# A change to a kernel

A Trainium2 kernel in raw Bass. Each change is traced through the code before it is run; then its result is given, and at the end why.

## The inputs

From the reference program:

~~~python
kernel_name = 'mk_decoder_preln_d1_seqx_r8_6cd3f8'
~~~

The reference program's inputs, by name, type and shape:

~~~text
x: float32 [8, 128, 256]
ctx_2048: float32 [8, 128, 256]
L0_attn_Wq: float32 [256, 256]
L0_attn_bq: float32 [256]
L0_attn_Wk: float32 [256, 64]
L0_attn_bk: float32 [64]
L0_attn_Wv: float32 [256, 64]
L0_attn_bv: float32 [64]
L0_attn_Wo: float32 [256, 256]
L0_attn_bo: float32 [256]
L0_ffn_gate_w: float32 [16, 256]
L0_ffn_sgate_w: float32 [1, 256]
L0_ffn_w13: float32 [16, 352, 256]
L0_ffn_w2: float32 [16, 256, 176]
L0_ffn_shared_gate_up_w: float32 [1408, 256]
L0_ffn_shared_down_w: float32 [256, 704]
~~~

## The kernel

This version passes the check below. Parts that the changes do not touch are left out, as marked.

~~~python
from contextlib import ExitStack
import numpy as np
import concourse.bass as bass
from concourse import mybir
F32 = mybir.dt.float32
F32R = mybir.dt.float32r
BF16 = mybir.dt.bfloat16
U32 = mybir.dt.uint32
U16 = mybir.dt.uint16
I32 = mybir.dt.int32
ALU = mybir.AluOpType
ACT = mybir.ActivationFunctionType
AX = mybir.AxisListType
B, T, D = 8, 128, 256
NH, DH, NG = 16, 16, 4
PAD = 32
BLK = 4
TILES = 4
STK = 64
# ... lines 20 to 23 left out
NE, HE, HS = 16, 176, 704
SC = -(-HS // 128)
# ... lines 26 to 44 left out
SCALE = DH ** -0.5
EPS = 1e-5
# ... lines 47 to 53 stand in the diff
        def sb(name, shape, dt=F32):
            return ctx.enter_context(nc.sbuf_tensor(name, shape, dt))
        def bank(name, dt=F32):
            return ctx.enter_context(nc.psum_tensor(name, [128, 2048 // mybir.dt.size(dt)], dt))
        def sem(name):
            return ctx.enter_context(nc.semaphore(name))
        base = -(-nc.sbuf_base // 32) * 32
        cursor = [base]
        def place(name, shape, dt=F32):
            n = 1
            for extent in shape[1:]:
                n *= extent
            at = cursor[0]
            cursor[0] = at + -(-n * mybir.dt.size(dt) // 32) * 32
            return nc.alloc_sbuf_tensor_at(name, shape, dt, offset=at)
        ident = place("ident", [128, 128])
# ... lines 70 to 92 left out
        neg_max = place("neg_max", [128, TILES, BLK])
# ... lines 94 to 114 left out
        after = place("after", [NE, NBLK])
# ... lines 116 to 166 left out
        cursor[0] = max(cursor[0], after_self)
        cross_at = cursor[0]
# ... lines 169 to 176 stand in the diff
        probs = place("probs", [128, TILES, BLK, 128])
        probs_t = place("probs_t", [128, TILES, BLK, 128])
        values_tc = place("values_tc", [128, BLK, 128])
# ... lines 180 to 194 left out
        ps_s = [pb[g][:, :] for g in range(TILES)]
        ps_x, ps_q, ps_o, ps_w = pb[4], pb[5], pb[6], pb[7]
# ... lines 197 to 209 left out
        x_rest = sem("x_rest")
# ... lines 211 to 218 left out
        pads_ready = sem("pads_ready")
# ... lines 220 to 224 left out
        rstd1_ready = sem("rstd1_ready")
# ... lines 226 to 239 left out
        qt_ready = sem("qt_ready")
        kt_ready = sem("kt_ready")
        scores_psum = [sem("scores_psum_s"), sem("scores_psum_c")]
        max_ready = [sem("max_ready_s"), sem("max_ready_c")]
        probs_ready = [sem("probs_ready_s"), sem("probs_ready_c")]
        probs_t_psum = [sem("probs_t_psum_s"), sem("probs_t_psum_c")]
        probs_t_ready = [[sem("probs_t_ready_s0"), sem("probs_t_ready_s1")],
# ... lines 247 to 251 left out
        attn_ready = [sem("attn_ready_s"), sem("attn_ready_c")]
        attn_t_psum = sem("attn_t_psum")
        attn_t_ready = sem("attn_t_ready")
# ... lines 255 to 258 left out
        ve_ready = [sem("ve_ready_s"), sem("ve_ready_c")]
        rstd_ready = [sem("rstd_ready_s"), sem("rstd_ready_c")]
        xn2_ready = sem("xn2_ready")
# ... lines 262 to 271 stand in the diff
        x3_ready = sem("x3_ready")
        xn3_ready = sem("xn3_ready")
# ... lines 274 to 324 left out
        SELF, CROSS = 0, 1
        @block.sync
        def _(sp):
            sp.dma_start(x[:, 0:2, 0:D], x_in[0:2].rearrange("b p d -> p b d")).then_inc(x_first, 16)
            sp.dma_start(wqkv[:, :, :], wqkv_in.rearrange("(k p) n -> p k n", p=128)).then_inc(wqkv_loaded, 16)
            sp.dma_start(rope[:, :, :], rope_in).then_inc(rope_loaded, 16)
            sp.dma_start(x[:, 2:B, 0:D], x_in[2:B].rearrange("b p d -> p b d")).then_inc(x_rest, 16)
            sp.dma_start(ctx_sb[:, :, :], ctx_in.rearrange("b p d -> p b d")).then_inc(ctx_loaded, 16)
            sp.dma_start(gate[:, :, :], gate_in.rearrange("(k p) n -> p k n", p=128)).then_inc(gate_loaded, 16)
            sp.dma_start(iota[:, :], iota_in.partition_broadcast(128)).then_inc(gate_loaded, 16)
            sp.dma_start(tri[:, :, :].bitcast(U16), tri_in).then_inc(gate_loaded, 16)
            sp.dma_start(upto[:, :], upto_in).then_inc(gate_loaded, 16)
            sp.dma_start(x[:, 0:B, D + TOPK:XW], picks_in).then_inc(gate_loaded, 16)
            sp.dma_start(dump[:, :], dump_in).then_inc(gate_loaded, 16)
            sp.dma_start(sw_raw[:, :], shared_in[0]).then_inc(sw_loaded, 16)
# ... lines 340 to 345 stand in the diff
                sp.dma_start(sw_raw[:, :], shared_in[c]).then_inc(sw_loaded, 16)
                if c == 1:
                    sp.dma_start(x_slots[EMPTY:EMPTY + 128, :], zero_b[:, :].bitcast(F32)).then_inc(rows_zeroed, 16)
                for e in range(NZERO * (c - 1), NZERO * c):
                    if e < NE:
# ... lines 351 to 356 stand in the diff
            def load_rows(n):
                if n >= RB:
                    sp.wait_ge(xbt_psum, n - RB + 1)
                    sp.wait_ge(ids_ready, n - RB + 1)
                row = sp.value_load(table[0:1, NBLK + n:NBLK + n + 1], min_val=0, max_val=EMPTY)
                sp.dma_start(xb[:, n % RB, :], x_slots[bass.ds(row, 128), :]).then_inc(xb_loaded[n % RB], 16)
            def load_down(n):
                if n >= RB:
                    sp.wait_ge(yb_psum, n - RB + 1)
                e = sp.value_load(table[0:1, n:n + 1], min_val=0, max_val=NE - 1)
                sp.dma_start(w2[:, n % RB, :, :].rearrange("p k d -> p (k d)"),
                             w2_in[bass.ds(e, 1)].rearrange("e p k d -> p (e k d)")).then_inc(w2_loaded[n % RB], 16)
            sp.wait_ge(x3_ready, B)
            sp.wait_ge(table_ready, 3)
            for n in range(RB - 1):
                load_down(n)
            sp.wait_ge(scattered, 16 * TOPK * B)
# ... lines 374 to 390 left out
        def _(pool):
# ... lines 392 to 395 left out
            pool.memset(v_pad[:, :, :], 1.0).then_inc(pads_ready, 1)
            pool.wait_ge(pads_ready, 4)
            pool.wait_ge(var1_ready, 1)
            pool.tensor_tensor(rstd1[:, 0:2], ve1[:, 0:2], expo[:, 0:2], ALU.pow).then_inc(rstd1_ready, 1)
            pool.wait_ge(ident_loaded, 16)
            pool.tensor_copy(ident_b[:, :], ident[:, :]).then_inc(ident_b_ready, 1)
            def turn(f):
# ... lines 403 to 410 left out
                if not isinstance(f, int) or f:
                    pool.wait_ge(qk_low, 2 * f)
                pool.tensor_tensor(qk[:, :], turned[:, :], swapped[:, :], ALU.add).then_inc(qk_ready, 1)
# ... lines 414 to 420 stand in the diff
            pool.wait_ge(wo_loaded, 32)
            for b in range(B):
# ... lines 423 to 429 stand in the diff
                                   ).then_inc(rstd_ready[kind], 1)
            def pad_context(c):
                if not isinstance(c, int) or c:
                    pool.wait_ge(values_psum[CROSS], 2 * c)
# ... lines 434 to 453 stand in the diff
                pool.wait_ge(swh_ready, c + 1)
                pool.tensor_tensor(sw_l[:, bass.ds(c, 1), :].rearrange("p c n -> p (c n)"), sw_raw[:, :],
                                   sw_h[:, bass.ds(c, 1), :].rearrange("p c n -> p (c n)").bitcast(F32), ALU.subtract
                                   ).then_inc(swl_ready, 1)
            def keep_rows(b):
                pool.wait_ge(xn3_ready, b + 1)
                pool.tensor_copy(x[:, bass.ds(b, 1), 0:D].rearrange("p b d -> p (b d)"), xn3[:, :]).then_inc(xn3_kept, 1)
            def scatter(b):
                for k in range(TOPK):
# ... lines 463 to 503 stand in the diff
            inverse_deviation(CROSS, B - 1)
            keep_rows(B - 1)
            scatter(5)
            scatter(6)
# ... lines 508 to 518 left out
        def _(act):
            act.dma_start(ident[:, :], ident_in).then_inc(ident_loaded, 16)
            act.dma_start(bqkv[:, :], bqkv_in.partition_broadcast(128)).then_inc(rope_loaded, 16)
            act.dma_start(masks[:, :, :].bitcast(U16), masks_in).then_inc(masks_loaded, 16)
            act.dma_start(bo[:, :], bo_in.partition_broadcast(128)).then_inc(wo_loaded, 16)
            act.dma_start(wo[:, :, :], wo_in.rearrange("(k p) n -> p k n", p=128)).then_inc(wo_loaded, 16)
            def front_a(f):
                act.wait_ge(xt1_psum, f + 1)
                act.activation(xt1[:, :, :], ps_w[:, 0:KC * 128].rearrange("p (k n) -> p k n", k=KC), ACT.Copy
                               ).then_inc(xt1_ready, 1)
            def front_c(f, u):
                act.wait_ge(q_psum, 2 * f + u + 1)
                act.activation(qt[:, u, :, :], ps_q[:, :].rearrange("p (j n) -> p j n", j=BLK), ACT.Copy, scale=SCALE
                               ).then_inc(qt_ready, 1)
            def cross_q(c, u):
# ... lines 534 to 550 stand in the diff
                               ).then_inc(probs_t_ready[kind][g // 2], 1)
            def take_values(kind, b):
                act.wait_ge(values_psum[kind], 2 * b + 2)
                act.activation((values_t if kind == SELF else values_tc)[:, :, :],
                               ps_o[:, :].rearrange("p (j n) -> p j n", j=BLK), ACT.Copy).then_inc(values_taken[kind], 1)
            def take_attn_t(b):
                act.wait_ge(attn_t_psum, b + 1)
                act.activation(attn_t[:, :, :], ps_x[:, 0:KC * 128].rearrange("p (k n) -> p k n", k=KC), ACT.Copy
                               ).then_inc(attn_t_ready, 1)
            def take_xth(b, source):
                act.wait_ge(xt3_psum, b + 1)
                act.activation(xth[:, :, bass.ds(b * T, T)],
                               source[:, 0:KC * 128].rearrange("p (k n) -> p k n", k=KC), ACT.Copy
                               ).then_inc(xth_ready, 1)
            def route_exps(i):
                bs = LOTS[i]
                act.wait_ge(shifted_ready, i + 1)
                act.activation(ex[:, bs, :], ex[:, bs, :], ACT.Exp).then_inc(exps_ready, 1)
                act.activation(ex_g[:, bs], logits_of(i)[:, :, NE], ACT.Exp, scale=-1.0).then_inc(exps_ready, 1)
            def iteration(t, cross_on, tail_on, lot=None):
# ... lines 571 to 601 stand in the diff
            front_c(0, 0)
            front_c(0, 1)
# ... lines 604 to 614 left out
            def high_hidden(n):
# ... lines 616 to 618 left out
                act.activation(hid_h[:, n % 2, :], hid[:, n % 2, :], ACT.Copy).then_inc(hidh_ready, 1)
            def take_y(half):
                act.wait_ge(down_done, (half + 1) * SC)
# ... lines 622 to 632 stand in the diff
            gate(0)
            take_values(CROSS, B - 1)
# ... lines 635 to 680 left out
        def _(dve):
# ... lines 682 to 688 left out
            def first_norms(bs):
                done = bs.start
                for b in range(bs.start, bs.stop):
                    dve.bn_stats(stat1[:, b, :], x[:, b, 0:D]).then_inc(stats1_ready, 1)
                for b in range(bs.start, bs.stop):
                    dve.wait_ge(stats1_ready, done + b + 1)
                    dve.bn_aggr(mv1[:, b, :], stat1[:, b, :]).then_inc(stats1_ready, 1)
                dve.wait_ge(stats1_ready, 2 * bs.stop)
                dve.tensor_scalar(ve1[:, bs], mv1[:, bs, 1], EPS, None, ALU.add).then_inc(var1_ready, 1)
            def front_n(f):
                if not isinstance(f, int) or f:
                    dve.wait_ge(xt1_psum, f)
                dve.tensor_scalar(xn1[:, :], one(x[:, :, 0:D], f), mv1[:, bass.ds(f, 1), 0], rstd1[:, bass.ds(f, 1)], ALU.subtract, ALU.mult).then_inc(xn1_ready, 1)
            def front_r(f):
                dve.wait_ge(qkv_psum, f + 1)
                dve.tensor_tensor(qkv[:, :], ps_w[:, 0:QKV], bqkv[:, :], ALU.add).then_inc(qkv_ready, 1)
# ... lines 705 to 709 left out
            def front_p(f):
                queries, keys, q_parts, k_parts = stacks()
                dve.wait_ge(qk_ready, f + 1)
                dve.tensor_copy(q_parts[:, :, 0:2, :], queries.unsqueeze(2).broadcast_to([128, NH, 2, DH])
                                ).then_inc(qk_high, 1)
                dve.tensor_copy(k_parts[:, :, 0:3:2, :], keys.unsqueeze(2).broadcast_to([128, NG, 2, DH])
                                ).then_inc(qk_high, 1)
            def front_l(f):
                queries, keys, q_parts, k_parts = stacks()
# ... lines 719 to 723 left out
            def front_v(f):
                if not isinstance(f, int) or f:
                    dve.wait_ge(values_psum[SELF], 2 * f)
                dve.tensor_copy(v_pad[:, :, 0:DH], qkv[:, ROT:QKV].rearrange("p (g d) -> p g d", g=NG)
                                ).then_inc(v_ready, 1)
# ... lines 729 to 739 stand in the diff
                                ).then_inc(probs_t_ready[kind][g // 2], 1)
            def normalise(kind, b, inverse, result):
                dve.wait_ge(rows_psum[kind], b + 1)
                heads = ps_o[:, :].rearrange("p (h c) -> p h c", h=NH)
                dve.reciprocal(inverse[:, :], heads[:, :, DH]).then_inc(inv_ready[kind], 1)
                dve.wait_ge(inv_ready[kind], b + 1)
                if kind == SELF:
                    heads = heads.rearrange("p (j g) c -> p j g c", j=BLK)
                    dve.tensor_tensor(result[:, :].rearrange("p (g j d) -> p j g d", g=NG, j=BLK), heads[:, :, :, 0:DH],
                                      inverse[:, :].rearrange("p (j g) -> p j g", j=BLK).unsqueeze(3).broadcast_to([128, BLK, NG, DH]),
                                      ALU.mult).then_inc(attn_ready[kind], 1)
                else:
                    dve.tensor_tensor(result[:, :].rearrange("p (h d) -> p h d", h=NH), heads[:, :, 0:DH],
                                      inverse[:, :].unsqueeze(2).broadcast_to([128, NH, DH]), ALU.mult
                                      ).then_inc(attn_ready[kind], 1)
            def carry_wait(i):
                dve.memset(spare[:, i:i + 1], 0.0)
            def statistics(kind, b):
                rows_ready = (x2_ready, x3_ready)[kind]
                dve.wait_ge(rows_ready, b + 1)
                carry_wait(2 * kind)
                dve.bn_stats(stat2[:, kind, :], one(x2, b)).then_inc(stat_ready[kind], 1)
                dve.wait_ge(stat_ready[kind], b + 1)
                carry_wait(2 * kind + 1)
                dve.bn_aggr(mv2[:, kind, :], stat2[:, kind, :]).then_inc(mv_ready[kind], 1)
                dve.wait_ge(mv_ready[kind], b + 1)
                dve.tensor_scalar(ve2[:, kind:kind + 1], mv2[:, kind, 1:2], EPS, None, ALU.add
                                  ).then_inc(ve_ready[kind], 1)
            def cross_rows(b):
                normalise(CROSS, b, inv_c, attn_c)
                dve.wait_ge(attn_ready[CROSS], b + 1)
                dve.tensor_tensor(one(x2, b), attn_c[:, :], one(x2, b), ALU.add).then_inc(x3_ready, 1)
            def third_norm(b):
                dve.wait_ge(rstd_ready[CROSS], b + 1)
                dve.tensor_scalar(xn3[:, :], one(x2, b), mv2[:, CROSS, 0:1], rstd2[:, CROSS:CROSS + 1],
                                  ALU.subtract, ALU.mult).then_inc(xn3_ready, 1)
            def second_norm(b):
                dve.wait_ge(rstd_ready[SELF], b + 1)
                dve.tensor_scalar(xn2[:, :], one(x2, b), mv2[:, SELF, 0:1], rstd2[:, SELF:SELF + 1],
                                  ALU.subtract, ALU.mult).then_inc(xn2_ready, 1)
            def stack_queries(b):
# ... lines 781 to 790 stand in the diff
                cols = bass.ds(b * T, T)
                dve.tensor_tensor(xtl[:, :, cols], source[:, 0:KC * 128].rearrange("p (k n) -> p k n", k=KC),
                                  xth[:, :, cols].bitcast(F32), ALU.subtract).then_inc(xtl_ready, 1)
# ... lines 794 to 801 left out
            def route_top(i):
# ... lines 803 to 805 left out
                dve.tensor_reduce(ex_sum[:, bs], ex[:, bs, :], AX.X, ALU.add).then_inc(chain1, 1)
# ... lines 807 to 827 left out
            def route_slots(i):
# ... lines 829 to 834 left out
                link(dve.tensor_reduce(slot_s[:, bs, :], picked[:, 0:nb, :, :], AX.X, ALU.add))
                dve.scalar_tensor_tensor(slots[:, TOPK * bs.start:TOPK * bs.stop].rearrange("p (b k) -> p b k", k=TOPK),
                                         top_f[:, bs, 0:TOPK], float(REGION), slot_s[:, bs, :], ALU.mult, ALU.add
# ... lines 838 to 871 stand in the diff
                    route_top(lot)
                normalise(SELF, t, inv, attn)
                if cross_on:
                    take_probs_t(CROSS, t - 1, 0)
                if not last:
                    front_k(t + 1)
                if cross_on:
# ... lines 879 to 900 stand in the diff
            front_n(0)
            dve.wait_ge(rope_loaded, 32)
            front_r(0)
            dve.wait_ge(pads_ready, 4)
            front_p(0)
            front_l(0)
            front_v(0)
# ... lines 908 to 914 stand in the diff
            dve.tensor_tensor(gate_l[:, :, :], gate[:, :, :], gate_h[:, :, :].bitcast(F32), ALU.subtract
                              ).then_inc(gate_l_ready, 1)
            iteration(1, True, False)
            dve.wait_ge(rstd1_ready, 3)
# ... lines 919 to 960 left out
            def finish(half):
                dve.wait_ge(down_done, (half + 1) * SC)
# ... lines 963 to 971 left out
            second_norm(B - 1)
            stack_queries(B - 1)
            cross_rows(B - 2)
# ... lines 975 to 982 stand in the diff
            route_top(1)
# ... lines 984 to 1067 left out
        def _(pe):
            def front_a(f):
                pe.wait_ge(xn1_ready, f + 1)
                if not isinstance(f, int) or f >= 2:
                    pe.wait_ge(x2_ready, f - 1)
                for k in range(KC):
                    ins = pe.transpose(ps_w[:, 128 * k:128 * k + 128], xn1[:, 128 * k:128 * k + 128], ident[:, :])
                ins.then_inc(xt1_psum, 1)
            def front_b(f):
                pe.wait_ge(xt1_ready, f + 1)
                for k in range(KC):
                    ins = pe.matmul(ps_w[:, 0:QKV], xt1[:, k, :], wqkv[:, k, :], start=k == 0, stop=k == KC - 1)
                ins.then_inc(qkv_psum, 1)
            def stacked(parts, first):
                return parts[:, first:first + 2, :].rearrange("p h s -> p (h s)").bitcast(F32)
            def front_c(f, u):
# ... lines 1084 to 1086 left out
                elif not isinstance(f, int) or f >= 2:
                    pe.wait_ge(qtc_ready, 2 * (f - 1))
                for j in range(BLK):
                    first = 2 * BLK * u + 2 * j
# ... lines 1091 to 1096 left out
            def scores(kind, b, u):
                queries = qt if kind == SELF else qtc
                for g in (2 * u, 2 * u + 1):
                    pe.matmul(ps_s[g], ident_b[:, :], masks[:, kind, :], start=True, stop=False)
                for j in range(BLK):
                    for g in (2 * u, 2 * u + 1):
                        rows = slice(STK * (g % 2), STK * (g % 2) + STK)
                        keys = kt[rows, u, :] if kind == SELF else ktc[rows, u, j, :]
                        ins = pe.matmul(ps_s[g][:, 128 * j:128 * j + 128], queries[rows, u, j, :], keys,
# ... lines 1106 to 1117 stand in the diff
                for g in (2 * u, 2 * u + 1):
                    out_rows = slice(PAD * g, PAD * g + PAD)
                    if kind == SELF:
# ... lines 1121 to 1133 left out
            def turn_attn(b):
                pe.wait_ge(attn_ready[SELF], b + 1)
# ... lines 1136 to 1138 left out
            def project(b):
                pe.wait_ge(attn_t_ready, b + 1)
                if isinstance(b, int) and b == B - 1:
                    pe.wait_ge(x2_ready, b)
                else:
                    pe.wait_ge(kt_ready, b + 2)
# ... lines 1145 to 1161 stand in the diff
                    pe.wait_ge(qtc_ready, 2 * c + 1)
                else:
                    pe.wait_ge(qt_ready, 2 * (min(c, B - 2) + 2 if isinstance(c, int) else c + 2))
                for j in range(BLK):
                    first = BLK * j + 2 * u
                    ins = pe.transpose(ps_q[:, 128 * j:128 * j + 128], stacked(qc_stk, first), ident[:, :])
                ins.then_inc(qc_psum, 1)
# ... lines 1169 to 1182 left out
            def logits(i):
                pe.wait_ge(gate_l_ready, 1)
                bs = LOTS[i]
                pe.wait_ge(xtl_ready, bs.stop)
                for b in range(bs.start, bs.stop):
                    at = LOGITS_AT[i] + NG2 * (b - bs.start)
                    cols = slice(T * b, T * b + T)
                    ins = three(ps_r[i][:, at:at + NG2],
                                [(xth[:, k, cols], gate_h[:, k, :]) for k in range(KC)],
                                [(xtl[:, k, cols], gate_l[:, k, :]) for k in range(KC)], True, True)
                ins.then_inc(logits_psum, 1)
            def ranks(i):
# ... lines 1195 to 1201 left out
                for b in range(bs.stop - 1):
                    later = max(b + 1, bs.start)
                    n = bs.stop - later
                    ins = pe.matmul(ps_r[i][:, at + NE * (later - bs.start):at + NE * nb].rearrange("p (b e) -> p b e", e=NE),
                                    tri[:, 1, :], mask[:, b, :].unsqueeze(1).broadcast_to([128, n, NE]),
                                    start=False, stop=b == bs.stop - 2)
                ins.then_inc(rank_psum, 1)
# ... lines 1209 to 1273 stand in the diff
                                    start=b == 0, stop=b == B - 1)
                ins.then_inc(counts_psum, 1)
# ... lines 1276 to 1301 left out
            pe.wait_ge(pads_ready, 4)
# ... lines 1303 to 1308 left out
            front_c(0, 1)
            keep_clock(WARM[3])
            pe.wait_ge(ident_b_ready, 1)
# ... lines 1312 to 1318 stand in the diff
            iteration(B - 2, True, True, 0)
            iteration(B - 1, True, True)
# ... lines 1321 to 1328 left out
            def turn_rows(half, pair):
                m = 2 * half + pair
                pe.wait_ge(yt_ready, 2 * half + 2)
                for i in range(2):
                    for k in range(KC):
                        at = T * (2 * pair + i)
                        ins = pe.transpose(ps_rows[pair][:, D * i + 128 * k:D * i + 128 * k + 128], y_t[:, k, at:at + T],
                                           ident[:, :])
# ... lines 1337 to 1354 stand in the diff
            rows_of(1)
            ranks(1)
            turn_values(CROSS, B - 1)
            rows_of(2)
            pe.wait_ge(attn_ready[CROSS], B)
# ... lines 1360 to 1446 left out
def bf16_bits(table):
    return (table.astype(np.float32).view(np.uint32) >> 16).astype(np.uint16)
def lay_out(inputs):
# ... lines 1450 to 1455 stand in the diff
    got["bqkv_in"] = np.concatenate([a["L0_attn_bq"][columns], a["L0_attn_bk"], a["L0_attn_bv"]])
    got["wo_in"] = a["L0_attn_Wo"]
    got["bo_in"] = a["L0_attn_bo"]
# ... lines 1459 to 1463 left out
    got["rope_in"] = np.stack([np.tile(np.concatenate([cos, cos], 1), (1, heads)),
                               np.tile(np.concatenate([-sin, sin], 1), (1, heads))], axis=1).astype(f)
    i, j = np.arange(T)[:, None], np.arange(T)[None, :]
    seen = [(i >= j) & ((j >= i - 64) | (j < 4)), i >= j]
    got["masks_in"] = np.stack([np.tile(np.where(s, 0.0, MASKED), (1, BLK)) for s in seen], axis=1)
# ... lines 1469 to 1485 left out
    got["upto_in"] = np.concatenate([e[:, None] <= e[None, :], np.ones((NE, 128)), np.tile(n, (NE, 1))], axis=1).astype(f)
# ... lines 1487 to 1502 left out
    decoder_layer(nc, out=out, **args)
    r = run_bass_kernel_spmd(nc, [{f"{k}_dram": v for k, v in arrays.items()}], core_ids=[0])
    return r.results[0]["out_dram"]
~~~

## The check

Each version is built for the chip and then run in the instruction-level simulator with its race detector on. The run must end, and the outputs must be finite and agree with the reference within bounds. A version can fail by a data race, a semaphore race, a deadlock, NaN or inf, wrong values, a read of memory that it has not written, or a refusal by the build. The simulator fills memory that was never written with NaN and refuses most reads of bytes that still belong to an earlier tile.

## Change 1, to the kernel above

~~~diff
--- before.py
+++ after.py
@@ -47,7 +47,7 @@
 MASKED = -1e30
 LATER = (slice(2, 4), slice(4, B))
 WARM = (13, 3, 22, 3)
-def decoder_layer(nc, x_in, ctx_in, wqkv_in, bqkv_in, wo_in, bo_in, rope_in, masks_in, gate_in,
+def decoder_layer(nc, x_in, ctx_in, ctxt_in, wqkv_in, bqkv_in, wo_in, bo_in, rope_in, masks_in, gate_in,
                   w13_in, w2_in, shared_in, ident_in, iota_in, tri_in, upto_in, table_in, picks_in, dump_in, packs_in, out):
     ctx = ExitStack()
     with ctx:
@@ -169,8 +169,7 @@
         ctx_sb = place("ctx_sb", [128, B, D])
         xn2 = place("xn2", [128, D])
         qc_stk = place("qc_stk", [128, NH, STK], F32R)
-        ctx_rows = place("ctx_rows", [128, D])
-        c_stk = place("c_stk", [128, NH, STK], F32R)
+        ctxt = place("ctxt", [128, 2, BLK, 128])
         c_pad = place("c_pad", [128, BLK, TILES, PAD])
         qtc = place("qtc", [128, 2, BLK, 128], F32R)
         ktc = place("ktc", [128, 2, BLK, 128], F32R)
@@ -262,10 +261,8 @@
         xn2_high = sem("xn2_high")
         xn2_low = sem("xn2_low")
         c_pad_ready = sem("c_pad_ready")
-        ctx_rows_ready = sem("ctx_rows_ready")
-        ctx_high = sem("ctx_high")
-        ctx_low = sem("ctx_low")
-        ct_psum = sem("ct_psum")
+        ctxt_loaded = sem("ctxt_loaded")
+        ktc_high = sem("ktc_high")
         ktc_ready = sem("ktc_ready")
         qc_psum = sem("qc_psum")
         qtc_ready = sem("qtc_ready")
@@ -340,6 +337,13 @@
             for i in range(4):
                 es = slice(4 * i, 4 * i + 4)
                 sp.dma_start(w13[:, es, :, :], w13_in[:, es, :, :]).then_inc(w13_loaded, 16)
+            def load_keys(c):
+                if c:
+                    sp.wait_ge(ktc_ready, 2 * c)
+                sp.dma_start(ctxt[:, :, :, :].rearrange("p u j n -> p (u j n)"), ctxt_in[c]).then_inc(ctxt_loaded, 16)
+            load_keys(0)
+            load_keys(1)
+            load_keys(2)
             sp.wait_ge(zeros_ready, 1)
             for c in range(1, SC):
                 sp.wait_ge(swl_ready, c)
@@ -351,6 +355,7 @@
                         sp.dma_start(x_slots[REGION * e:REGION * e + REGION, :].rearrange("(p r) d -> p r d", p=128),
                                      zero_b[:, :].bitcast(F32).unsqueeze(1).broadcast_to([128, REGION // 128, XW])
                                      ).then_inc(rows_zeroed, 16)
+                load_keys(c + 2)
             sp.wait_ge(swl_ready, SC)
             sp.dma_start(ends[:, :, :, :], table_in).then_inc(table_loaded, 16)
             sp.dma_start(packs[:, :], packs_in).then_inc(table_loaded, 16)
@@ -414,7 +419,6 @@
             pool.wait_ge(rope_loaded, 32)
             turn(0)
             pool.memset(qc_stk[:, :, :].bitcast(F32), 0.0).then_inc(pads_ready, 1)
-            pool.memset(c_stk[:, :, :].bitcast(F32), 0.0).then_inc(pads_ready, 1)
             pool.memset(c_pad[:, :, :, :], 1.0).then_inc(pads_ready, 1)
             pool.wait_ge(x_first, 16)
             pool.wait_ge(x_rest, 16)
@@ -423,7 +427,7 @@
                 ins = pool.tensor_tensor(x2[:, b, :], x[:, b, 0:D], bo[:, :], ALU.add)
             ins.then_inc(xb_ready, 1)
             pool.wait_ge(ctx_loaded, 16)
-            pool.wait_ge(pads_ready, 7)
+            pool.wait_ge(pads_ready, 6)
             def inverse_deviation(kind, b):
                 pool.wait_ge(ve_ready[kind], b + 1)
                 pool.tensor_tensor(rstd2[:, kind:kind + 1], ve2[:, kind:kind + 1], expo[:, 0:1], ALU.pow
@@ -434,20 +438,18 @@
                 pool.tensor_copy(c_pad[:, :, :, 0:DH],
                                  ctx_sb[:, bass.ds(c, 1), :].rearrange("p b (j g d) -> p (b j) g d", j=BLK, g=TILES)
                                  ).then_inc(c_pad_ready, 1)
-            def stack_context(c):
-                first = isinstance(c, int) and c == 0
-                source = ctx_sb[:, bass.ds(c, 1), :]
-                parts = c_stk[:, :, :].rearrange("p h (s d) -> p h s d", d=DH)
-                if not first:
-                    pool.wait_ge(ct_psum, 2 * c)
-                    pool.wait_ge(ctx_low, c)
-                pool.tensor_copy(parts[:, :, 0:3:2, :], source.rearrange("p b (h d) -> p (b h) d", h=NH)
-                                 .unsqueeze(2).broadcast_to([128, NH, 2, DH])).then_inc(ctx_high, 1)
-                pool.tensor_copy(ctx_rows[:, :], source.rearrange("p b d -> p (b d)")).then_inc(ctx_rows_ready, 1)
-                pool.wait_ge(ctx_high, c + 1)
-                pool.wait_ge(ctx_rows_ready, c + 1)
-                pool.tensor_tensor(parts[:, :, 1, :], ctx_rows[:, :].rearrange("p (h d) -> p h d", h=NH),
-                                   parts[:, :, 0, :].bitcast(F32), ALU.subtract).then_inc(ctx_low, 1)
+            def split_keys(c):
+                pool.wait_ge(ctxt_loaded, 16 * c + 16)
+                if not isinstance(c, int) or c:
+                    pool.wait_ge(scores_psum[CROSS], 4 * c)
+                if not isinstance(c, int) or c:
+                    pad_context(c - 1)
+                pool.tensor_copy(ktc[:, :, :, :], ctxt[:, :, :, :]).then_inc(ktc_high, 1)
+                pool.wait_ge(ktc_high, c + 1)
+                for low in (slice(PAD, STK), slice(STK + PAD, 2 * STK)):
+                    pool.tensor_tensor(ktc[low, :, :, :], ctxt[low, :, :, :], ktc[low, :, :, :].bitcast(F32), ALU.subtract
+                                       ).then_inc(ktc_ready, 1)
+                pool.wait_ge(ktc_ready, 2 * c + 2)
             def split_shared(c):
                 pool.wait_ge(sw_loaded, 16 * c + 16)
                 pool.tensor_copy(sw_h[:, bass.ds(c, 1), :].rearrange("p c n -> p (c n)"), sw_raw[:, :]).then_inc(swh_ready, 1)
@@ -463,41 +465,39 @@
                     pool.indirect_dma_start(x_slots[:, :], bass.IndirectOffsetOnAxis(slots[:, TOPK * b + k:TOPK * b + k + 1], 0),
                                             x[:, b, :], None).then_inc(scattered, 16)
             def iteration(t, cross_on, tail_on):
-                if cross_on:
-                    pad_context(t - 1)
+                if tail_on:
+                    split_shared(t - 2)
                 turn(t + 1)
                 if tail_on:
                     inverse_deviation(CROSS, t - 2)
-                stack_context(t)
-                if not tail_on:
+                else:
                     pool.wait_ge(var1_ready, 2 + t)
                     pool.tensor_tensor(rstd1[:, LATER[t]], ve1[:, LATER[t]], expo[:, LATER[t]], ALU.pow
                                        ).then_inc(rstd1_ready, 1)
+                split_keys(t)
                 if tail_on:
                     keep_rows(t - 2)
-                    split_shared(t - 2)
                 inverse_deviation(SELF, t)
             iteration(0, False, False)
             iteration(1, True, False)
             with pool.Fori(2, B - 1) as t:
                 iteration(t, True, True)
-            pad_context(B - 2)
+            split_shared(SC - 1)
+            inverse_deviation(CROSS, B - 3)
+            split_keys(B - 1)
+            keep_rows(B - 3)
+            inverse_deviation(SELF, B - 1)
             pool.wait_ge(rows_zeroed, 16 * (NE + 1))
             pool.wait_ge(gate_loaded, 96)
             pool.wait_ge(xn3_kept, LOT)
             pool.wait_ge(slots_ready, 1)
             scatter(0)
-            inverse_deviation(CROSS, B - 3)
-            stack_context(B - 1)
-            keep_rows(B - 3)
+            pad_context(B - 1)
             scatter(1)
-            inverse_deviation(SELF, B - 1)
-            pad_context(B - 1)
-            scatter(2)
             inverse_deviation(CROSS, B - 2)
             keep_rows(B - 2)
+            scatter(2)
             scatter(3)
-            split_shared(SC - 1)
             pool.wait_ge(xn3_kept, B - 1)
             pool.wait_ge(slots_ready, 2)
             scatter(4)
@@ -534,17 +534,12 @@
                 act.wait_ge(qc_psum, 2 * c + u + 1)
                 act.activation(qtc[:, u, :, :], ps_q[:, :].rearrange("p (j n) -> p j n", j=BLK), ACT.Copy, scale=SCALE
                                ).then_inc(qtc_ready, 1)
-            def cross_k(c, u):
-                act.wait_ge(ct_psum, 2 * c + u + 1)
-                act.activation(ktc[:, u, :, :], ps_x[:, :].rearrange("p (j n) -> p j n", j=BLK), ACT.Copy
-                               ).then_inc(ktc_ready, 1)
-            def exps(kind, b, u):
-                for g in (2 * u, 2 * u + 1):
-                    act.wait_ge(max_ready[kind], 4 * b + g + 1)
-                    for j in range(BLK):
-                        ins = act.activation(probs[:, g, j, :], ps_s[g][:, 128 * j:128 * j + 128], ACT.Exp,
-                                             bias=neg_max[:, g, j:j + 1])
-                    ins.then_inc(probs_ready[kind], 1)
+            def exps(kind, b, g):
+                act.wait_ge(max_ready[kind], 4 * b + g + 1)
+                for j in range(BLK):
+                    ins = act.activation(probs[:, g, j, :], ps_s[g][:, 128 * j:128 * j + 128], ACT.Exp,
+                                         bias=neg_max[:, g, j:j + 1])
+                ins.then_inc(probs_ready[kind], 1)
             def take_probs_t(kind, b, g):
                 act.wait_ge(probs_t_psum[kind], 4 * b + g + 1)
                 act.activation(probs_t[:, g, :, :], ps_s[g].rearrange("p (j n) -> p j n", j=BLK), ACT.Copy
@@ -571,31 +566,33 @@
                 last = isinstance(t, int) and t == B - 1
                 if tail_on:
                     take_values(CROSS, t - 2)
+                if not last:
+                    front_a(t + 1)
+                for g in range(TILES):
+                    exps(SELF, t, g)
                 if lot is not None:
                     route_exps(lot)
-                exps(SELF, t, 0)
-                if not last:
-                    front_a(t + 1)
-                if cross_on:
-                    cross_k(t - 1, 0)
+                if cross_on:
                     cross_q(t - 1, 0)
-                exps(SELF, t, 1)
-                if cross_on:
-                    cross_k(t - 1, 1)
+                take_probs_t(SELF, t, 2)
+                take_probs_t(SELF, t, 3)
+                if cross_on:
                     cross_q(t - 1, 1)
-                take_probs_t(SELF, t, 2)
+                    exps(CROSS, t - 1, 0)
                 take_values(SELF, t)
                 if cross_on:
-                    exps(CROSS, t - 1, 0)
+                    exps(CROSS, t - 1, 1)
                 if tail_on:
                     take_xth(t - 2, ps_x)
                 if cross_on:
-                    exps(CROSS, t - 1, 1)
-                take_attn_t(t)
+                    exps(CROSS, t - 1, 2)
+                    exps(CROSS, t - 1, 3)
                 if not last:
                     front_c(t + 1, 0)
+                take_attn_t(t)
                 if cross_on:
                     take_probs_t(CROSS, t - 1, 2)
+                    take_probs_t(CROSS, t - 1, 3)
                 if not last:
                     front_c(t + 1, 1)
             front_a(0)
@@ -622,11 +619,12 @@
                 act.activation(y_t[:, 0, :], ps_y[0][:, :], ACT.Copy).then_inc(yt_ready, 1)
             take_values(CROSS, B - 2)
             for u in range(2):
-                cross_k(B - 1, u)
                 cross_q(B - 1, u)
-            take_xth(B - 2, ps_x)
             exps(CROSS, B - 1, 0)
             exps(CROSS, B - 1, 1)
+            take_xth(B - 2, ps_x)
+            exps(CROSS, B - 1, 2)
+            exps(CROSS, B - 1, 3)
             route_exps(1)
             take_probs_t(CROSS, B - 1, 1)
             take_probs_t(CROSS, B - 1, 2)
@@ -729,11 +727,10 @@
             def front_k(f):
                 dve.wait_ge(k_psum, f + 1)
                 dve.tensor_copy(kt[:, :, :], ps_w[:, 0:256].rearrange("p (u n) -> p u n", u=2)).then_inc(kt_ready, 1)
-            def row_max(kind, b, u):
-                for g in (2 * u, 2 * u + 1):
-                    dve.wait_ge(scores_psum[kind], 4 * b + g + 1)
-                    dve.tensor_reduce(neg_max[:, g, :], ps_s[g].rearrange("p (j n) -> p j n", j=BLK), AX.X, ALU.max,
-                                      negate=True).then_inc(max_ready[kind], 1)
+            def row_max(kind, b, g):
+                dve.wait_ge(scores_psum[kind], 4 * b + g + 1)
+                dve.tensor_reduce(neg_max[:, g, :], ps_s[g].rearrange("p (j n) -> p j n", j=BLK), AX.X, ALU.max,
+                                  negate=True).then_inc(max_ready[kind], 1)
             def take_probs_t(kind, b, g):
                 dve.wait_ge(probs_t_psum[kind], 4 * b + g + 1)
                 dve.tensor_copy(probs_t[:, g, :, :], ps_s[g].rearrange("p (j n) -> p j n", j=BLK)
@@ -781,10 +778,10 @@
                 queries = xn2[:, :].rearrange("p (h d) -> p h d", h=NH)
                 parts = qc_stk[:, :, :].rearrange("p h (s d) -> p h s d", d=DH)
                 dve.wait_ge(xn2_ready, b + 1)
-                dve.tensor_copy(parts[:, :, 0:2, :], queries.unsqueeze(2).broadcast_to([128, NH, 2, DH])
+                dve.tensor_copy(parts[:, :, 0:3:2, :], queries.unsqueeze(2).broadcast_to([128, NH, 2, DH])
                                 ).then_inc(xn2_high, 1)
                 dve.wait_ge(xn2_high, b + 1)
-                dve.tensor_tensor(parts[:, :, 2, :], queries, parts[:, :, 0, :].bitcast(F32), ALU.subtract
+                dve.tensor_tensor(parts[:, :, 1, :], queries, parts[:, :, 0, :].bitcast(F32), ALU.subtract
                                   ).then_inc(xn2_low, 1)
             def take_xtl(b, source):
                 dve.wait_ge(xth_ready, b + 1)
@@ -838,34 +835,38 @@
                                          ).then_inc(slots_ready, 1)
             def iteration(t, cross_on, tail_on, lot=None):
                 last = isinstance(t, int) and t == B - 1
+                if cross_on:
+                    second_norm(t - 1)
+                    stack_queries(t - 1)
+                for g in range(TILES):
+                    row_max(SELF, t, g)
                 if last:
                     route_slots(0)
-                if cross_on:
-                    second_norm(t - 1)
                 if lot is not None:
                     route_shift(lot)
-                row_max(SELF, t, 0)
-                if cross_on:
-                    stack_queries(t - 1)
-                row_max(SELF, t, 1)
+                if not last:
+                    front_r(t + 1)
+                if not tail_on:
+                    dve.wait_ge(x_rest, 16)
+                    first_norms(LATER[t])
+                take_probs_t(SELF, t, 0)
+                take_probs_t(SELF, t, 1)
                 if tail_on:
                     cross_rows(t - 2)
-                take_probs_t(SELF, t, 0)
+                    statistics(CROSS, t - 2)
+                if cross_on:
+                    row_max(CROSS, t - 1, 0)
+                    row_max(CROSS, t - 1, 1)
                 if not last:
-                    front_r(t + 1)
-                take_probs_t(SELF, t, 1)
-                if tail_on:
-                    statistics(CROSS, t - 2)
-                take_probs_t(SELF, t, 3)
-                if cross_on:
-                    row_max(CROSS, t - 1, 0)
+                    front_p(t + 1)
                 if tail_on:
                     third_norm(t - 2)
+                if cross_on:
+                    row_max(CROSS, t - 1, 2)
                 if not last:
-                    front_p(t + 1)
                     front_l(t + 1)
                 if cross_on:
-                    row_max(CROSS, t - 1, 1)
+                    row_max(CROSS, t - 1, 3)
                 if tail_on:
                     take_xtl(t - 2, ps_x)
                 if lot is not None:
@@ -879,22 +880,17 @@
                     take_probs_t(CROSS, t - 1, 1)
                 if not last:
                     front_v(t + 1)
-                if cross_on:
-                    take_probs_t(CROSS, t - 1, 3)
                 if lot is not None:
                     route_pick(lot)
-                if not tail_on:
-                    dve.wait_ge(x_rest, 16)
-                    first_norms(LATER[t])
+                if isinstance(t, int) and t < B - 2:
+                    dve.wait_ge(rstd1_ready, 2)
+                if not isinstance(t, int) or t < B - 2:
+                    front_n(t + 2)
                 dve.wait_ge(wo_psum, t + 1)
                 if isinstance(t, int):
                     dve.wait_ge(xb_ready, 1)
                 dve.tensor_tensor(one(x2, t), ps_w[:, 0:D], one(x2, t), ALU.add).then_inc(x2_ready, 1)
                 statistics(SELF, t)
-                if isinstance(t, int) and t < B - 2:
-                    dve.wait_ge(rstd1_ready, 2)
-                if not isinstance(t, int) or t < B - 2:
-                    front_n(t + 2)
             dve.wait_ge(x_first, 16)
             first_norms(slice(0, 2))
             dve.wait_ge(rstd1_ready, 1)
@@ -908,7 +904,7 @@
             front_k(0)
             front_n(1)
             iteration(0, False, False)
-            dve.wait_ge(pads_ready, 7)
+            dve.wait_ge(pads_ready, 6)
             dve.wait_ge(gate_loaded, 96)
             dve.tensor_copy(gate_h[:, :, :], gate[:, :, :]).then_inc(gate_h_ready, 1)
             dve.wait_ge(gate_h_ready, 1)
@@ -975,8 +971,10 @@
             statistics(CROSS, B - 2)
             third_norm(B - 2)
             row_max(CROSS, B - 1, 0)
+            row_max(CROSS, B - 1, 1)
             take_xtl(B - 2, ps_x)
-            row_max(CROSS, B - 1, 1)
+            row_max(CROSS, B - 1, 2)
+            row_max(CROSS, B - 1, 3)
             route_shift(1)
             take_probs_t(CROSS, B - 1, 0)
             take_probs_t(CROSS, B - 1, 3)
@@ -1106,12 +1104,11 @@
                                         start=False, stop=j == BLK - 1)
                         if j == BLK - 1:
                             ins.then_inc(scores_psum[kind], 1)
-            def transpose_probs(kind, b, u):
-                for g in (2 * u, 2 * u + 1):
-                    pe.wait_ge(probs_ready[kind], 4 * b + g + 1)
-                    for j in range(BLK):
-                        ins = pe.transpose(ps_s[g][:, 128 * j:128 * j + 128], probs[:, g, j, :], ident[:, :])
-                    ins.then_inc(probs_t_psum[kind], 1)
+            def transpose_probs(kind, b, g):
+                pe.wait_ge(probs_ready[kind], 4 * b + g + 1)
+                for j in range(BLK):
+                    ins = pe.transpose(ps_s[g][:, 128 * j:128 * j + 128], probs[:, g, j, :], ident[:, :])
+                ins.then_inc(probs_t_psum[kind], 1)
             def values(kind, b, u):
                 pe.wait_ge(probs_t_ready[kind][u], 2 * b + 2)
                 pe.wait_ge(v_ready if kind == SELF else c_pad_ready, b + 1)
@@ -1145,17 +1142,6 @@
                 for k in range(KC):
                     ins = pe.matmul(ps_w[:, 0:D], attn_t[:, k, :], wo[:, k, :], start=k == 0, stop=k == KC - 1)
                 ins.then_inc(wo_psum, 1)
-            def cross_keys(c, u):
-                pe.wait_ge(ctx_high, c + 1)
-                pe.wait_ge(ctx_low, c + 1)
-                if u:
-                    pe.wait_ge(ktc_ready, 2 * c + 1)
-                else:
-                    pe.wait_ge(attn_t_ready, c + 1)
-                for j in range(BLK):
-                    first = BLK * j + 2 * u
-                    ins = pe.transpose(ps_x[:, 128 * j:128 * j + 128], stacked(c_stk, first), ident[:, :])
-                ins.then_inc(ct_psum, 1)
             def cross_queries(c, u):
                 pe.wait_ge(xn2_low, c + 1)
                 if u:
@@ -1209,65 +1195,66 @@
             def iteration(t, cross_on, tail_on, lot=None):
                 c = t - 1
                 last = isinstance(t, int) and t == B - 1
-                if lot is not None:
-                    logits(lot)
                 pe.wait_ge(qt_ready, 2 * t + 1)
                 pe.wait_ge(kt_ready, t + 1)
                 scores(SELF, t, 0)
+                if not last:
+                    front_a(t + 1)
+                pe.wait_ge(qt_ready, 2 * t + 2)
+                scores(SELF, t, 1)
+                if lot is not None:
+                    logits(lot)
+                if not last:
+                    front_b(t + 1)
+                transpose_probs(SELF, t, 0)
+                transpose_probs(SELF, t, 1)
+                if cross_on:
+                    cross_queries(c, 0)
                 if tail_on:
                     turn_values(CROSS, t - 2)
-                pe.wait_ge(qt_ready, 2 * t + 2)
-                scores(SELF, t, 1)
-                if not last:
-                    front_a(t + 1)
+                transpose_probs(SELF, t, 2)
+                transpose_probs(SELF, t, 3)
+                if cross_on:
+                    pe.wait_ge(ktc_ready, 2 * t)
+                    pe.wait_ge(qtc_ready, 2 * t - 1)
+                    pe.wait_ge(probs_t_ready[SELF][0], 2 * t + 2)
+                    scores(CROSS, c, 0)
+                    cross_queries(c, 1)
+                if tail_on:
+                    pe.wait_ge(attn_ready[CROSS], t - 1)
+                values(SELF, t, 0)
+                values(SELF, t, 1)
+                if cross_on:
+                    pe.wait_ge(qtc_ready, 2 * t)
+                    scores(CROSS, c, 1)
                 if lot is not None:
                     pe.wait_ge(exps_ready, 2 * lot + 2)
                 if last:
                     pe.wait_ge(slots_ready, 1)
-                if cross_on:
-                    cross_keys(c, 0)
-                    cross_queries(c, 0)
-                transpose_probs(SELF, t, 0)
-                if not last:
-                    front_b(t + 1)
-                if cross_on:
-                    cross_keys(c, 1)
-                    cross_queries(c, 1)
-                transpose_probs(SELF, t, 1)
-                if cross_on:
-                    pe.wait_ge(qtc_ready, 2 * t - 1)
-                    pe.wait_ge(ktc_ready, 2 * t - 1)
-                    pe.wait_ge(probs_t_ready[SELF][0], 2 * t + 2)
-                    scores(CROSS, c, 0)
-                if tail_on:
-                    pe.wait_ge(attn_ready[CROSS], t - 1)
-                values(SELF, t, 0)
-                values(SELF, t, 1)
-                if cross_on:
-                    pe.wait_ge(qtc_ready, 2 * t)
-                    pe.wait_ge(ktc_ready, 2 * t)
-                if cross_on:
-                    scores(CROSS, c, 1)
                 if tail_on:
                     third_norm(t - 2, ps_x)
+                if cross_on:
+                    transpose_probs(CROSS, c, 0)
                 turn_values(SELF, t)
+                if cross_on:
+                    transpose_probs(CROSS, c, 1)
                 if not last:
                     front_c(t + 1, 0)
                 if cross_on:
-                    transpose_probs(CROSS, c, 0)
+                    transpose_probs(CROSS, c, 2)
                 if tail_on:
                     pe.wait_ge(xtl_ready, t - 1)
                 turn_attn(t)
                 if cross_on:
-                    transpose_probs(CROSS, c, 1)
+                    transpose_probs(CROSS, c, 3)
+                if not last:
+                    front_c(t + 1, 1)
                 project(t)
+                if cross_on:
+                    values(CROSS, c, 0)
+                    values(CROSS, c, 1)
                 if lot is not None:
                     ranks(lot)
-                if not last:
-                    front_c(t + 1, 1)
-                if cross_on:
-                    values(CROSS, c, 0)
-                    values(CROSS, c, 1)
             def count_experts():
                 for b in range(B):
                     ins = pe.matmul(ps_t[0:NE, COUNTS_AT:COUNTS_AT + 1], mask[:, b, :], tri[:, 1, 0:1],
@@ -1312,7 +1299,7 @@
             pe.wait_ge(masks_loaded, 16)
             pe.wait_ge(wo_loaded, 32)
             iteration(0, False, False)
-            pe.wait_ge(pads_ready, 7)
+            pe.wait_ge(pads_ready, 6)
             iteration(1, True, False)
             with pe.Fori(2, B - 2) as t:
                 iteration(t, True, True)
@@ -1337,18 +1324,17 @@
                 ins.then_inc(rows_turned, 1)
             turn_values(CROSS, B - 2)
             for u in range(2):
-                cross_keys(B - 1, u)
                 cross_queries(B - 1, u)
+            pe.wait_ge(ktc_ready, 2 * B)
             scores(CROSS, B - 1, 0)
             pe.wait_ge(qtc_ready, 2 * B)
-            pe.wait_ge(ktc_ready, 2 * B)
             third_norm(B - 2, ps_x)
             scores(CROSS, B - 1, 1)
             pe.wait_ge(x2_ready, B)
             logits(1)
             rows_of(0)
-            transpose_probs(CROSS, B - 1, 0)
-            transpose_probs(CROSS, B - 1, 1)
+            for g in range(TILES):
+                transpose_probs(CROSS, B - 1, g)
             pe.wait_ge(attn_ready[CROSS], B - 1)
             values(CROSS, B - 1, 0)
             values(CROSS, B - 1, 1)
@@ -1450,6 +1436,9 @@
     a = {k: np.asarray(v) for k, v in inputs.items()}
     f = np.float32
     got = {"x_in": a["x"], "ctx_in": a["ctx_2048"]}
+    keys = a["ctx_2048"].reshape(B, T, BLK, 2, 2, DH).transpose(0, 4, 5, 3, 2, 1)
+    keys = np.stack([keys, keys, keys, np.zeros_like(keys)], axis=2)
+    got["ctxt_in"] = keys.reshape(B, 128, 2 * BLK * 128)
     heads = np.arange(NH).reshape(2, 2, BLK).transpose(0, 2, 1).reshape(-1)
     columns = (heads[:, None] * DH + np.arange(DH)).reshape(-1)
     got["wqkv_in"] = np.concatenate([a["L0_attn_Wq"][:, columns], a["L0_attn_Wk"], a["L0_attn_Wv"]], axis=1)
~~~

### Trace

1. Hunks in order.
 - Signature gains `ctxt_in`. `ctx_rows` and `c_stk` go and `ctxt` [128,2,4,128] comes. Four semaphores go; `ctxt_loaded` and `ktc_high` come.
 - SP gains `load_keys`.
 - Pool loses one memset (7 becomes 6) and `stack_context`, gains `split_keys`, and reorders `split_shared`, `keep_rows`, scatters and pads.
 - ACT loses `cross_k`; `exps` becomes per tile; `front_a`, `front_c` and `take_probs_t` move.
 - DVE: per-tile `row_max`, query parts 0:3:2 and 1, moved `first_norms` and `front_n`.
 - PE loses `cross_keys`; per-tile `transpose_probs`; `logits`, `ranks`, `front_a`, `front_c` move; new `ktc_ready` waits.
 - Host builds `ctxt_in`.

2. Space and names. Removed: 1024 + 4096 bytes. Added: 2·4·128·4 = 4096. The region shrinks by 1024. `ctxt` is written by the DMA, then read by Pool behind `ctxt_loaded`. How `args` is formed is left out.

3. Is the host layout right? The old transpose took heads `first = BLK*j + 2*u` and the next one, with rows (head, part, d). The reshape gives (B,T,j,u,i,d); the transpose gives (B,i,d,u,j,T); stacking at axis 2 gives (B,i,s,d,u,j,T). Row = 64i + 16s + d, and columns are (u,j,T). `scores` reads `ktc[rows, u, j, :]` with rows 64·(g%2). The layouts agree.

4. Are the split products right? `ktc` first receives high everywhere. Rows 32:64 and 96:128 then receive `ctxt - high`: part 2 becomes low and part 3 is 0 − 0. Keys are (high, high, low, 0). Queries are now high in 0 and 2, low in 1. Products: hh, lh, hl. Part 3 of the queries is zero from the memset. Leaving either side unchanged would have broken this; both moved.

5. Can the `ctxt` load overtake Pool's reads? `load_keys(c)` waits `ktc_ready` ≥ 2c. For c=1 that is 2, both subtractions of split 0; for c=7 it is 14. The copy is finished too, because `ktc_high` is awaited before the subtractions. Only one load is in flight, so `16*c+16` cannot be met by two DMAs' partial increments. The partition slices start at 32 and 96 and both in0 and in1 start there. Each Pool core reads partitions it owns, and `ktc_high` is awaited besides.

6. Can SP and Pool block each other? SC = 6, so the loop issues keys 3..7 after 0, 1, 2. Pool t=2: `split_shared(0)` needs `sw_loaded` 16, already issued. SP c=1 needs `ktc_ready` 4 (passed in t=1) and `swl_ready` 1, then key 3 waits 6, from `split_keys(2)`. Pool t=3: `split_shared(1)` needs 32, issued before key 3. Pool t=6: `split_shared(4)` needs 80, behind key 5 (`ktc_ready` 10, from t=4). The tail `split_shared(5)` needs c=5's load, behind key 6 (12, from t=5); key 7 waits 14, from t=6. No cycle. The zeroing DMAs of that loop are therefore issued before Pool's `rows_zeroed` wait.

7. Is `ktc` overwritten while PE reads it? `split_keys(c)` waits `scores_psum[CROSS]` ≥ 4c, all four tiles of c−1. PE reads after `ktc_ready` ≥ 2t with c=t−1; in the tail ≥ 2B. `split_keys(1)` waits 4, met by PE iteration 1, which needs only split 0.

8. Does `pad_context(c-1)` come in time? PE iteration t ends with `values(CROSS,t-1)` needing `c_pad_ready` t; `split_keys(t)` provides it after the cross scores. It waits `values_psum[CROSS]` 2(t−1), from the end of iteration t−1. Pads 0..6 come this way and 7 explicitly.

9. Cycle search over iteration t. ACT `cross_q(t-1,0)` needs PE's query transpose, after SELF transposes 0,1 only. PE `scores(CROSS,c,0)` needs DVE's SELF copies 0,1, which precede `cross_rows`. ACT copies SELF 2,3 before `cross_q(…,1)`, in PE's order. DVE `row_max(CROSS,…,0/1)` needs only u=0 scores. `front_p(t+1)` needs `turn(t+1)`, which Pool runs before the wait in `split_keys(t)`. `third_norm(t-2)` needs the pow, also before that wait. `take_xtl` needs ACT `take_xth`, after `exps(CROSS,1)`; PE transposes xn3 before the CROSS transposes. ACT `front_c(t+1,0)` needs PE's transpose, after CROSS transposes 0,1; PE `turn_attn` follows. No instruction waits backwards.

10. Banks. `front_a(t+1)` writes `ps_w` early: `x2_ready` ≥ t covers the last projection's read, and at t=0 `kt_ready` ≥ 1 covers `front_k(0)`. `project` waits `kt_ready` b+2. In `front_c(·,1)` before `project`, lines 1084 to 1086 and 1091 to 1096 are left out. Formerly `project(t)`, with its `kt_ready` wait, sat between the two calls, so the key transposes must finish in the first call.
 `ps_s[0..1]`: cross scores wait `probs_t_ready[SELF][0]` 2t+2; [2..3] follow `values(SELF,t,1)`. This also protects `neg_max` and `probs`.
 `ps_x`: the removed `attn_t_ready` wait of `cross_keys` is replaced by `project(t-1)`'s own wait earlier on PE, whose queue runs matmuls in order by the Trainium skill's TensorE page. `turn_attn` still waits `xtl_ready`.

11. Routing. The waits on `exps_ready` and `slots_ready` formerly stood before `cross_keys` and `cross_queries`; now `cross_queries` passes earlier. Does a logit bank become `ps_q`? The definition of `ps_r` is left out. Waits now stand before `third_norm(..., ps_x)`, consistent with `ps_x`; no printed line shows an overwrite. `logits(0)` in t=6 needs `xtl_ready` of four batches, given by t=5.

12. DVE and Pool reuse. `front_n(t+2)` waits `xt1_psum` t+2, so `xn1` is free; `rstd1_ready` 2 covers batches 2,3 at t=0,1, with `first_norms` issued before it and Pool's pow before `split_keys`. `qc_stk` is rewritten in t after DVE saw `scores_psum` of u=1, issued after both query transposes. For Pool's read, `xn3` is protected because `keep_rows(b-1)` precedes the pow for b in Pool order, through the tail: 5, 6, 7. `stat2`, `ve2` and `rstd2` reuse stays behind the rstd waits.

13. Tail. Both query transposes precede scores; the second waits `qtc_ready` 2c+1, covering u=0. `third_norm(B-2)` depends on DVE's call before its `row_max`. Scatters 0..3 follow `xn3_kept` LOT, 4 follows B−1. The earlier `swl_ready` 6 releases `ends` sooner; its placement is left out.

14. Forecast: no fault found on the printed lines. The riskiest new access is the single `ctxt` buffer with `ktc` rewritten in place, closed by `sp.wait_ge(ktc_ready, 2 * c)` and `pool.wait_ge(scores_psum[CROSS], 4 * c)`. The remaining risk lies in the unseen `ps_r` and `ends` placements. The version should pass.

Verdict before the run: it passes the check (chance of passing: 82 in 100).

### Result

The version passed the check.

## Why change 1 passed

A near version failed with a data race:

~~~text
RaceCondition: Serialization hazard (Pool instruction with Q7 core 0 reading SBUF partitions 32-47 then Pool instruction with Q7 core 2 reading SBUF partitions 32-47): the earlier instruction is Pool instruction #33 and engine Pool is only synchronized with Pool instructions through #32 when the current instruction issues; two Q7 cores both reading, or both writing, the same 16 SBUF partitions at the same time can corrupt data and hang the Pool engine (seen on trn2 hardware). Make the Pool engine wait for the earlier instruction's completion before it issues the current one.
Earlier instruction:
[cut]
~~~

From that version to this one:

~~~diff
--- before.py
+++ after.py
@@ -443,4 +443,6 @@
                 if not isinstance(c, int) or c:
                     pool.wait_ge(scores_psum[CROSS], 4 * c)
+                if not isinstance(c, int) or c:
+                    pad_context(c - 1)
                 pool.tensor_copy(ktc[:, :, :, :], ctxt[:, :, :, :]).then_inc(ktc_high, 1)
                 pool.wait_ge(ktc_high, c + 1)
@@ -448,4 +450,5 @@
                     pool.tensor_tensor(ktc[low, :, :, :], ctxt[low, :, :, :], ktc[low, :, :, :].bitcast(F32), ALU.subtract
                                        ).then_inc(ktc_ready, 1)
+                pool.wait_ge(ktc_ready, 2 * c + 2)
             def split_shared(c):
                 pool.wait_ge(sw_loaded, 16 * c + 16)
@@ -472,6 +475,4 @@
                     pool.tensor_tensor(rstd1[:, LATER[t]], ve1[:, LATER[t]], expo[:, LATER[t]], ALU.pow
                                        ).then_inc(rstd1_ready, 1)
-                if cross_on:
-                    pad_context(t - 1)
                 split_keys(t)
                 if tail_on:
@@ -482,5 +483,9 @@
             with pool.Fori(2, B - 1) as t:
                 iteration(t, True, True)
-            pad_context(B - 2)
+            split_shared(SC - 1)
+            inverse_deviation(CROSS, B - 3)
+            split_keys(B - 1)
+            keep_rows(B - 3)
+            inverse_deviation(SELF, B - 1)
             pool.wait_ge(rows_zeroed, 16 * (NE + 1))
             pool.wait_ge(gate_loaded, 96)
@@ -488,15 +493,10 @@
             pool.wait_ge(slots_ready, 1)
             scatter(0)
-            inverse_deviation(CROSS, B - 3)
-            split_keys(B - 1)
-            keep_rows(B - 3)
-            inverse_deviation(SELF, B - 1)
+            pad_context(B - 1)
             scatter(1)
-            pad_context(B - 1)
-            scatter(2)
             inverse_deviation(CROSS, B - 2)
             keep_rows(B - 2)
+            scatter(2)
             scatter(3)
-            split_shared(SC - 1)
             pool.wait_ge(xn3_kept, B - 1)
             pool.wait_ge(slots_ready, 2)
~~~

The easiest place to break is the end of `split_keys`. Its subtractions use `ktc[low, :, :, :]` with starts 32 and 96. Q7 cores are counted from the operand's start, so core 0 reads partitions 32-47 in the first and 96-111 in the second. A Pool instruction starting at partition 0 reads those same groups with cores 2 and 6.

The Trainium skill's GPSIMD page says consecutive Pool instructions are no barrier between the cores. The rule on two cores touching the same 16 partitions comes from the message.

On entry, `pool.wait_ge(ktc_high, c + 1)` separates the full copy from the first subtraction. The two subtractions touch disjoint partitions. On exit, `pool.wait_ge(ktc_ready, 2 * c + 2)` waits for both.

The near version lacked that exit wait. Its message, core 0 then core 2 on 32-47, fits the first subtraction followed by a partition-0 instruction; likely the `ALU.pow` in `inverse_deviation(SELF, 0)` after `split_keys(0)`, since the pair's text is cut. The waits on `ve_ready` or `xn3_ready` there do not wait for Pool's own subtractions. The passing version has the exit wait. Neither version was run on a chip here.

The trace in hindsight. The forecast was right, but no step gave the reason that mattered most. Step 5 is false in "Each Pool core reads partitions it owns": in the operand starting at 32, core 0 reads 32-47, which core 2 reads when the start is 0. Step 5 considered only the side covered by `ktc_high` and never examined the instruction after the subtractions; step 14 named a different riskiest access. The semaphore counts in steps 5 to 8 recount correctly. Steps 2, 10, 11 and 13 met left-out lines: `args`, part of `front_c`, `ps_r` and `ends`. The pass settles those doubts for the simulator only.

To carry over. When a change adds Pool instructions on a partition slice that does not start at 0, check that a Pool wait for completion or an explicit drain stands both before them and after the last one, wherever in an earlier or later Pool instruction another core reads the same 16 partitions that they read, or writes the same 16 that they write.
